# A change to a kernel

A Trainium2 kernel in raw Bass. Each change is traced through the code before it is run; then its result is given, and at the end why.

## The inputs

From the reference program:

~~~python
kernel_name = 'mk_xattn_ffn_d1_seqx_r8_1ece05'
~~~

The reference program's inputs, by name, type and shape:

~~~text
x: float32 [16, 256, 128]
ctx_768: float32 [16, 64, 96]
L0_xattn_Wq: float32 [128, 128]
L0_xattn_bq: float32 [128]
L0_xattn_Wk: float32 [96, 128]
L0_xattn_bk: float32 [128]
L0_xattn_Wv: float32 [96, 128]
L0_xattn_bv: float32 [128]
L0_xattn_Wo: float32 [128, 128]
L0_xattn_bo: float32 [128]
L0_ffn_gate_w: float32 [64, 128]
L0_ffn_gate_bias: float32 [64]
L0_ffn_eg_w: float32 [64, 64, 128]
L0_ffn_eu_w: float32 [64, 64, 128]
L0_ffn_ed_w: float32 [64, 128, 64]
L0_ffn_sg_w: float32 [128, 128]
L0_ffn_su_w: float32 [128, 128]
L0_ffn_sd_w: float32 [128, 128]
~~~

## The kernel

This version passes the check below. Parts that the changes do not touch are left out, as marked.

~~~python
from contextlib import ExitStack
import numpy as np
import concourse.bass as bass
from concourse import mybir
F32 = mybir.dt.float32
BF16 = mybir.dt.bfloat16
I32 = mybir.dt.int32
U32 = mybir.dt.uint32
ALU = mybir.AluOpType
ACT = mybir.ActivationFunctionType
AX = mybir.AxisListType
P = 128
B = 16
TPB = 2
TOK = TPB * P
KV = 64
D = 128
DC = 96
NH = 16
DH = D // NH
HP = NH // 2
VW = 2 * (DH + 1)
E = 64
INTER = 64
G = 8
TOPK = 6
QUAD = 4
SLOTS = 4
PAGES = E + B * TOK * TOPK // P
NQ = PAGES // QUAD
CODE, EXPERT, WEIGHT = D, D + 1, D + 2
PC = D + 3
FILL = B * TOK * TOPK // P // B
FIRST_FILL = PAGES % FILL
FILLS = PAGES // FILL
FILLS_AHEAD = 1 + (E - FIRST_FILL) // FILL + 1
NO_CODE = 1000000
SCALE = 1.0 / float(np.sqrt(DH))
EPS = 1e-5
BIG = 3.0e38
TAKEN = -1.0e38
ROUTE_STEPS = 20
PLACE_STEPS = 21
NCONST = 9
MADE = 12
def build(nc, x, ctx_rows, wq, bq, wk, bk, wv, bv, wo, bo, gate_w, gate_bias, eg, eu, ed, sg, su, sd, out, pages, results):
    with ExitStack() as ctx:
        def sb(name, shape, dt=F32):
            return ctx.enter_context(nc.sbuf_tensor(name, shape, dt))
        def ps(name, cols):
            return ctx.enter_context(nc.psum_tensor(name, [P, cols], F32))
        def sem(name):
            return ctx.enter_context(nc.semaphore(name))
        bank_s = [ps(f"bank_s{j}", 1024) for j in range(TPB)]
        bank_q = ps("bank_q", 512)
        bank_o = ps("bank_o", 512)
        bank_r = ps("bank_r", 512)
        bank_w = ps("bank_w", 512)
        xt_ps = [bank_s[0][:, i * 512:(i + 1) * 512] for i in range(2)]
        gu_ps = [bank_s[1][:, i * 512:(i + 1) * 512] for i in range(2)]
        w_gu = sb("w_gu", [P, E, 2 * INTER])
        w_d = sb("w_d", [INTER, E, D])
        sg_t = sb("sg_t", [D, P])
        su_t = sb("su_t", [D, P])
        sd_t = sb("sd_t", [P, D])
        x_all = sb("x_all", [P, B * TOK])
        xb = sb("xb", [P, B * TPB, D])
        ident = sb("ident", [P, P])
        before = sb("before", [P, P])
        before_h = sb("before_h", [P, P], BF16)
        ones_h = sb("ones_h", [P, P], BF16)
        head_mask = sb("head_mask", [P, NH])
        iota_e = sb("iota_e", [P, E])
        zeros = sb("zeros", [P, E])
        wq_s = sb("wq_s", [D, D])
        wk_s = sb("wk_s", [DC, D])
# ... lines 77 to 115 left out
        sig = sb("sig", [P, TPB, E])
        score = sb("score", [P, TPB, E])
        grp = sb("grp", [P, TPB, G + 4])
        grp_top = sb("grp_top", [P, TPB, 8])
        grp_rep = sb("grp_rep", [P, TPB, G + 4])
        msk = sb("msk", [P, TPB, E + 2])
        msk_rep = sb("msk_rep", [P, TPB, E + 2])
        top = sb("top", [P, TPB, 8])
        top_at = sb("top_at", [P, TPB, 8], U32)
        wsum = sb("wsum", [P, TPB])
        weight = sb("weight", [P, TPB, TOPK])
        chosen = sb("chosen", [P, TPB, E], BF16)
        ranks = sb("ranks", [P, 2, TPB, E])
        fill = sb("fill", [P, E])
        base2 = sb("base2", [P, E])
        next_page = [sb(f"next_page{t}", [P, E]) for t in range(TPB)]
        rank = sb("rank", [P, E])
        filled_to = sb("filled_to", [P, E])
        opens = sb("opens", [P, E])
        jump = sb("jump", [P, E])
        jumped = sb("jumped", [P, E])
        row = sb("row", [P, E])
        move = sb("move", [P, E])
        picked = sb("picked", [P, TOPK, E])
        expert_f = [sb(f"expert_f{t}", [P, TOPK]) for t in range(TPB)]
        place = [sb(f"place{t}", [P, TOPK]) for t in range(TPB)]
        place_i = [sb(f"place_i{t}", [P, TOPK], I32) for t in range(TPB)]
        payload = [sb(f"payload{t}", [P, TOPK, PC]) for t in range(TPB)]
        pg = [sb(f"pg{j}", [P, QUAD, PC]) for j in range(SLOTS)]
        codes = [sb(f"codes{j}", [P, QUAD], I32) for j in range(SLOTS)]
        scales = [sb(f"scales{j}", [P, QUAD]) for j in range(SLOTS)]
        digit = sb("digit", [1, QUAD])
        digits = sb("digits", [1, QUAD])
        expert_i = [sb(f"expert_i{j}", [1, 1], I32) for j in range(SLOTS)]
        spare = sb("spare", [P, 1])
        y_s = [sb(f"y_s{j}", [P, QUAD, D]) for j in range(SLOTS)]
        pxt = [sb(f"pxt{j}", [P, QUAD * P]) for j in range(2)]
        s_act = sb("s_act", [P, QUAD, INTER])
        h_s = [sb(f"h_s{j}", [P, QUAD, INTER]) for j in range(2)]
        h_t = [sb(f"h_t{j}", [INTER, QUAD, P]) for j in range(2)]
        sh_act = sb("sh_act", [P, TOK])
        sh_h = sb("sh_h", [P, TOK])
        routed = sb("routed", [P, TPB, D])
        w_flat = w_gu[:, :, :].rearrange("p e i -> p (e i)")
        ys = [w_flat[:, j * 2 * TOPK * D:(j + 1) * 2 * TOPK * D].rearrange("p (t k h) -> p t k h", t=2, k=TOPK)
              for j in range(SLOTS)]
        x_first, x_rest, const_in, gate_in = sem("x_first"), sem("x_rest"), sem("const_in"), sem("gate_in")
        ctx_in, raw_in, prefilled = sem("ctx_in"), sem("raw_in"), sem("prefilled")
        values_zeroed = sem("values_zeroed")
        silu_loaded = sem("silu_loaded")
        zeroed, made, halved, empty_ready = sem("zeroed"), sem("made"), sem("halved"), sem("empty_ready")
        dve_made, bvrep_ready, bias_done, bias_ready = sem("dve_made"), sem("bvrep_ready"), sem("bias_done"), sem("bias_ready")
        gwt_done, gwt_ready = sem("gwt_done"), sem("gwt_ready")
        st1_done, mv1_done, st2_done, mv2_done = sem("st1_done"), sem("mv1_done"), sem("st2_done"), sem("mv2_done")
        ve_done, rstd_done = sem("ve_done"), sem("rstd_done")
        xc_ready, xn_ready, xt_done, xts_ready = sem("xc_ready"), sem("xn_ready"), sem("xt_done"), sem("xts_ready")
        qkv_done, k_ready, q_ready = sem("qkv_done"), sem("k_ready"), sem("q_ready")
        kexp_ready, vblk_ready = sem("kexp_ready"), sem("vblk_ready")
        negated = sem("negated")
        scores_done, mx_done, shifted, p_ready = sem("scores_done"), sem("mx_done"), sem("shifted"), sem("p_ready")
        pt_done, pt_ready, pv_done = sem("pt_done"), sem("pt_ready"), sem("pv_done")
        rsum_done, o_ready, ot_done, ot_ready = sem("rsum_done"), sem("o_ready"), sem("ot_done"), sem("ot_ready")
        wo_done, x2_done = sem("wo_done"), sem("x2_done")
        x2c_ready, xn2_ready, x2t_done, x2t_ready = sem("x2c_ready"), sem("xn2_ready"), sem("x2t_done"), sem("x2t_ready")
        logit_done, sig_ready, route, chosen_ready = sem("logit_done"), sem("sig_ready"), sem("route"), sem("chosen_ready")
        ranks_done, ranks_ready, placed = sem("ranks_done"), sem("ranks_ready"), sem("placed")
        payload_x, place_ready, code_ready, spared, digits_done, packed = sem("payload_x"), sem("place_ready"), sem("code_ready"), sem("spared"), sem("digits_done"), sem("packed")
        scattered = [sem(f"scattered{t}") for t in range(TPB)]
        wgu_done, wgu_ready, wd_done, wd_ready = sem("wgu_done"), sem("wgu_ready"), sem("wd_done"), sem("wd_ready")
        page_in = [sem(f"page_in{j}") for j in range(SLOTS)]
        y_out = [sem(f"y_out{j}") for j in range(SLOTS)]
        pxt_done, pxt_ready, gu_done, act_ready, h_ready = sem("pxt_done"), sem("pxt_ready"), sem("gu_done"), sem("act_ready"), sem("h_ready")
        ht_done, ht_ready, y_done, y_ready = sem("ht_done"), sem("ht_ready"), sem("y_done"), sem("y_ready")
        sh_gate, sh_silu, sh_up, sh_ready, sh_done, sh_added = (sem("sh_gate"), sem("sh_silu"), sem("sh_up"), sem("sh_ready"),
                                                                sem("sh_done"), sem("sh_added"))
        ys_in = [sem(f"ys_in{j}") for j in range(SLOTS)]
        empty_zeroed, added, summed, out_done = sem("empty_zeroed"), sem("added"), sem("summed"), sem("out_done")
        x_v = x.rearrange("b (t p) h -> p (b t) h", p=P)
        out_v = out.rearrange("b (t p) h -> p (b t) h", p=P)
        eg_v = eg.rearrange("(w j a) i h -> w (a i) j h", j=2, a=2)
        eu_v = eu.rearrange("(w j a) i h -> w (a i) j h", j=2, a=2)
        ed_v = ed.rearrange("(w e) h i -> w h e i", e=4)
        fill_v = pages[FIRST_FILL * P:PAGES * P, :].rearrange("(k p r) c -> k p (r c)", p=P, r=FILL)
        quad_v = pages.rearrange("(q g p) c -> q p g c", g=QUAD, p=P)
        ys_v = results.rearrange("(t p k) h -> p t k h", p=P, k=TOPK)
        def line(ap):
            return ap.rearrange("(a n) -> a n", a=1)
        def col(ap):
            return ap.rearrange("(p a) -> p a", a=1)
        def stages(b):
            if not isinstance(b, int):
                return True, True, True, True, True, True
            return 0 <= b + 2 < B, b + 1 < B, 0 <= b < B, 1 <= b <= B, 2 <= b <= B + 1, 3 <= b
        def phase1(body):
            for b in range(-1, 4):
                body(b, b % 2)
            return range(4, B - 4, 2), range(B - 4, B + 3)
        block = ctx.enter_context(nc.Block())
        @block.sync
        def _(sp):
            def load_ctx(b):
                for half in range(2):
                    sp.dma_start(ctx_s[half * KV:(half + 1) * KV, :], ctx_rows[bass.ds(b, 1), :, :].rearrange(
                        "a s d -> (a s) d")).then_inc(ctx_in, 16)
            def load_raw(w):
                sp.dma_start(raw_w[:, 0:2, :], eg_v[bass.ds(w, 1), :, :, :].rearrange(
                    "a p j h -> (a p) j h")).then_inc(raw_in, 16)
                sp.dma_start(raw_w[:, 2:4, :], eu_v[bass.ds(w, 1), :, :, :].rearrange(
                    "a p j h -> (a p) j h")).then_inc(raw_in, 16)
                sp.dma_start(raw_w[:, 4:6, :].rearrange("p j (e i) -> p (j e) i", e=2), ed_v[
                    bass.ds(w, 1), :, :, :].rearrange("a h e i -> (a h) e i")).then_inc(raw_in, 16)
            def prefill(k):
                sp.wait_ge(prefilled, 16 * (k + 1))
                sp.dma_start(fill_v[bass.ds(k, 1), :, :].rearrange("k p c -> (k p) c"),
                             empty[:, :, :].rearrange("p r c -> p (r c)")).then_inc(prefilled, 16)
            def load_batch(b):
                sp.wait_ge(xt_done, b + 1)
                load_ctx(b + 1)
                sp.wait_ge(wd_done, b + 1)
                load_raw(b)
# ... lines 236 to 253 left out
            with sp.Fori(4, B - 1) as b:
                load_batch(b)
                prefill(b + 4)
            sp.wait_ge(wd_done, B)
            load_raw(B - 1)
            prefill(FILLS - 2)
            prefill(FILLS - 1)
            for t in range(TPB):
                sp.wait_ge(scattered[t], 16 * TOPK * B)
            def load_quads(i, first):
                for j in range(SLOTS):
                    q = i * SLOTS + j
                    if not first:
                        sp.wait_ge(code_ready, q - SLOTS + 1)
                    sp.dma_start(pg[j][:, :, :], quad_v[bass.ds(q, 1), :, :, :].rearrange(
                        "a p g c -> (a p) g c")).then_inc(page_in[j], 16)
            load_quads(0, True)
            with sp.Fori(1, NQ // SLOTS) as i:
                load_quads(i, False)
            for j in range(SLOTS):
                sp.wait_ge(y_out[j], 16 * QUAD * NQ // SLOTS)
            sp.wait_ge(gu_done, NQ)
            def load_results(i, first):
                for j in range(SLOTS):
                    n = i * SLOTS + j
                    if not first:
                        sp.wait_ge(summed, n - SLOTS + 1)
                    sp.dma_start(ys[j], ys_v[:, bass.ds(n * 2, 2), :, :]).then_inc(ys_in[j], 16)
            load_results(0, True)
            with sp.Fori(1, B // SLOTS) as i:
                load_results(i, False)
            sp.wait_ge(out_done, 16 * B)
        @block.gpsimd
        def _(pool):
            pool.memset(ident[:, :], 0.0).then_inc(zeroed, 1)
            pool.memset(before[:, :], 1.0).then_inc(zeroed, 1)
            pool.memset(head_mask[:, :], 1.0).then_inc(zeroed, 1)
            pool.memset(zeros[:, :], 0.0).then_inc(made, 1)
            pool.memset(eps_s[:, :], EPS).then_inc(made, 1)
            pool.memset(minus_half[:, :], -0.5).then_inc(made, 1)
            pool.memset(grp[:, :, G:], BIG).then_inc(made, 1)
            pool.memset(msk[:, :, E:], BIG).then_inc(made, 1)
            pool.wait_ge(zeroed, 3)
            pool.affine_select(out=ident[:, :], in_=ident[:, :], compare_op=ALU.not_equal, fill=1.0, base=0,
                               pattern=[[-1, P]], channel_multiplier=1).then_inc(made, 1)
            pool.affine_select(out=before[:, :], in_=before[:, :], compare_op=ALU.is_ge, fill=0.0, base=-1,
                               pattern=[[1, P]], channel_multiplier=-1).then_inc(made, 1)
            pool.affine_select(out=head_mask[:, :], in_=head_mask[:, :], compare_op=ALU.is_ge, fill=0.0, base=0,
                               pattern=[[-DH, NH]], channel_multiplier=1).then_inc(halved, 1)
            pool.wait_ge(halved, 1)
            pool.affine_select(out=head_mask[:, :], in_=head_mask[:, :], compare_op=ALU.is_ge, fill=0.0, base=DH - 1,
                               pattern=[[DH, NH]], channel_multiplier=-1).then_inc(made, 1)
            pool.iota(iota_e[:, :], [[1, E]], base=0, channel_multiplier=0,
                      allow_small_or_imprecise_dtypes=True).then_inc(made, 1)
            pool.iota(base2[:, :], [[P, E]], base=2 * P, channel_multiplier=0,
                      allow_small_or_imprecise_dtypes=True).then_inc(made, 1)
            for t in range(TPB):
                pool.iota(payload[t][:, :, CODE].bitcast(I32), [[1, TOPK]], base=t * P * TOPK - TOK * TOPK,
                          channel_multiplier=TOPK).then_inc(made, 1)
            pool.memset(v_all[:, :, :, :], 0.0).then_inc(values_zeroed, 1)
            def inverse_deviations(b, side, first, after):
                part = slice(first, after)
                pool.tensor_tensor(ve[:, part], mv[:, part, 1], eps_s[:, part], ALU.add).then_inc(ve_done, 1)
                pool.wait_ge(ve_done, b + 3)
                pool.tensor_tensor(rstd[side][:, part], ve[:, part], minus_half[:, part], ALU.pow).then_inc(rstd_done, 1)
            def centre(n, dst, part, centred):
                pool.tensor_tensor(dst[:, :, :], xb[:, bass.ds(TPB * n, TPB), :], mv[:, part, 0:1].to_broadcast([P, TPB, D]),
                                   ALU.subtract).then_inc(centred, 1)
            of_x, of_x2 = slice(0, TPB), slice(TPB, 2 * TPB)
            def expand_k(n):
                pool.wait_ge(k_ready, n + 1)
                pool.tensor_tensor(k_exp[:, :, :], k_t[:, :].unsqueeze(1).to_broadcast([P, NH, KV]),
                                   head_mask[:, :].unsqueeze(2).to_broadcast([P, NH, KV]),
                                   ALU.mult).then_inc(kexp_ready, 1)
            def wait_payload(n, t):
                pool.wait_ge(place_ready, TPB * n + t + 1)
                pool.wait_ge(payload_x, TPB * n + t + 1)
                pool.wait_ge(prefilled, 16 * (n + FILLS_AHEAD))
                pool.wait_ge(spared, TPB * n + t)
                pool.tensor_tensor(spare[:, :], zeros[:, 0:1], zeros[:, 0:1], ALU.add).then_inc(spared, 1)
            def scatter(t, ks=range(TOPK)):
                for k in ks:
                    pool.indirect_dma_start(out=pages[:, :], out_offset=bass.IndirectOffsetOnAxis(
                        ap=place_i[t][:, k:k + 1], axis=0), in_=payload[t][:, k, :], in_offset=None,
                        bounds_check=PAGES * P - 1, oob_is_err=False).then_inc(scattered[t], 16)
            def body(b, side):
                s0, s1, s2, so, s3, s4 = stages(b)
                if s3:
                    pool.wait_ge(mv2_done, TPB * (b - 1))
                    if not isinstance(b, int) or b >= 4:
                        pool.wait_ge(payload_x, TPB * (b - 3))
                    centre(b - 2, xn2[side], of_x2, x2c_ready)
                if s0:
                    pool.wait_ge(mv1_done, TPB * (b + 3))
                    pool.wait_ge(xt_done, b + 2)
                if s0 or s3:
                    inverse_deviations(b, side, 0 if s0 else TPB, 2 * TPB if s3 else TPB)
                if s3:
                    pool.wait_ge(rstd_done, b + 3)
                    pool.wait_ge(x2c_ready, b - 1)
                    pool.tensor_tensor(xn2[side][:, :, :], xn2[side][:, :, :],
                                       rstd[side][:, of_x2].unsqueeze(2).to_broadcast([P, TPB, D]), ALU.mult).then_inc(xn2_ready, TPB)
                if s0:
                    centre(b + 2, xn, of_x, xc_ready)
                if s1:
                    expand_k(b + 1)
                if s4:
                    wait_payload(b - 3, 0)
                    scatter(0)
                    wait_payload(b - 3, 1)
                    scatter(1)
            pool.wait_ge(mv1_done, TPB)
            inverse_deviations(-2, 0, 0, TPB)
            centre(0, xn, of_x, xc_ready)
            loop, last = phase1(body)
            with pool.Fori(loop.start, loop.stop, loop.step) as b:
                body(b, 0)
                body(b + 1, 1)
            for b in last:
                body(b, b % 2)
            def quads(i):
                for j in range(SLOTS):
                    q = i * SLOTS + j
                    pool.wait_ge(code_ready, q + 1)
                    pool.wait_ge(y_ready, q + 1)
                    pool.wait_ge(spared, q + TPB * B)
                    pool.tensor_tensor(spare[:, :], zeros[:, 0:1], zeros[:, 0:1], ALU.add).then_inc(spared, 1)
                    for g in range(QUAD):
                        pool.indirect_dma_start(out=results[:, :], out_offset=bass.IndirectOffsetOnAxis(
                            ap=codes[j][:, g:g + 1], axis=0), in_=y_s[j][:, g, :], in_offset=None,
                            bounds_check=B * TOK * TOPK - 1, oob_is_err=False).then_inc(y_out[j], 16)
            with pool.Fori(0, NQ // SLOTS) as i:
                quads(i)
        @block.scalar
        def _(act):
            def copy(dst, src):
                return act.activation(dst, src, ACT.Copy)
            def transposed_x(n):
                act.wait_ge(xt_done, n + 1)
                copy(xn_t[:, :], bank_q[:, 0:TOK]).then_inc(xts_ready, 1)
                copy(ctx_t[:, :], bank_q[0:DC, TOK:TOK + P]).then_inc(xts_ready, 1)
            def evacuate_qk(n):
                act.wait_ge(qkv_done, n + 1)
                act.activation(k_t[:, :], bank_q[:, TOK:TOK + KV], ACT.Identity, bias=bk_s[:, 0:1]).then_inc(k_ready, 1)
                act.activation(q_t[:, :], bank_q[:, 0:TOK], ACT.Identity, bias=bqs_s[:, 0:1], scale=SCALE).then_inc(q_ready, 1)
            def transposed_x2(n):
                act.wait_ge(x2t_done, n + 1)
                copy(x2_t[:, :], bank_r[:, 0:TOK]).then_inc(x2t_ready, 1)
                copy(x_all[:, bass.ds(n * TOK, TOK)], bank_r[:, 0:TOK]).then_inc(x2t_ready, 1)
            def exps(b, j):
                if j == 0:
                    act.wait_ge(shifted, b + 1)
                    act.activation(p_s[:, j, :], p_s[:, j, :], ACT.Exp).then_inc(p_ready, 1)
                else:
                    act.wait_ge(negated, b + 1)
                    for h in range(NH):
                        part = slice(h * KV, (h + 1) * KV)
                        last = act.activation(p_s[:, j, part], bank_s[j][:, part], ACT.Exp, bias=minus_max[:, h:h + 1])
                    last.then_inc(p_ready, 1)
            def copy_pt(b, j):
                act.wait_ge(pt_done, TPB * b + j + 1)
                copy(p_t[:, j, :], bank_s[j][:, :]).then_inc(pt_ready, 1)
            def sigmoid_exp(n):
                act.wait_ge(logit_done, n + 1)
                act.activation(sig[:, :, :].rearrange("p t e -> p (t e)"), bank_r[:, TOK:TOK + TPB * E], ACT.Exp,
                               scale=-1.0).then_inc(sig_ready, 1)
# ... lines 420 to 425 left out
            def scale_x(n, side):
                act.wait_ge(xc_ready, n + 1)
                for t in range(TPB):
                    act.activation(xn[:, t, :], xn[:, t, :], ACT.Identity, scale=rstd[side][:, t:t + 1]).then_inc(xn_ready, 1)
            def copy_ranks(n):
                act.wait_ge(ranks_done, n + 1)
                act.wait_ge(placed, PLACE_STEPS * TPB * n)
                copy(ranks[:, :, :, :].rearrange("p a t e -> p (a t e)"), bank_r[:, 0:TOK]).then_inc(ranks_ready, 1)
            def fill_payload(n, side, t):
                act.wait_ge(xn2_ready, TPB * n + t + 1)
                act.wait_ge(scattered[t], 16 * TOPK * n)
                copy(payload[t][:, :, 0:D], xn2[side][:, t, :].unsqueeze(1).to_broadcast([P, TOPK, D])).then_inc(payload_x, 1)
            def gate_up_weights(w):
                act.wait_ge(wgu_done, w + 2)
                copy(w_gu[:, bass.ds(4 * w, 4), :].rearrange("p e (u i) -> p u e i", u=2),
                     bank_w[:, :].rearrange("p (u e i) -> p u e i", u=2, e=4)).then_inc(wgu_ready, 1)
            def down_weights(w):
                act.wait_ge(wd_done, w + 2)
                for a in range(2):
                    copy(w_d[:, bass.ds(4 * w, 4), :].rearrange("p (j a) h -> p j a h", a=2)[:, :, a, :],
                         bank_w[a * INTER:(a + 1) * INTER, 0:2 * P].rearrange("p (j h) -> p j h", j=2)).then_inc(wd_ready, 1)
            def body(b, side):
                s0, s1, s2, so, s3, s4 = stages(b)
                if s1:
                    transposed_x(b + 1)
                if s4:
                    copy_ranks(b - 3)
                    fill_payload(b - 3, 1 - side, 0)
                if s2:
                    exps(b, 0)
                if s1:
                    evacuate_qk(b + 1)
                if s2:
                    exps(b, 1)
                if s3:
                    transposed_x2(b - 2)
                if so:
                    act.wait_ge(ot_done, b)
                    copy(o_t[:, :], bank_o[:, 0:TOK]).then_inc(ot_ready, 1)
                if s3:
                    sigmoid_exp(b - 2)
                if s2:
                    copy_pt(b, 0)
                if s1:
                    evacuate_v(b + 1)
                if s4:
                    fill_payload(b - 3, 1 - side, 1)
                if s2:
                    copy_pt(b, 1)
                if s0:
                    scale_x(b + 2, side)
                if s2:
                    gate_up_weights(b)
                    down_weights(b)
# ... lines 480 to 495 left out
            def page_x(q, j):
                act.wait_ge(pxt_done, q + 1)
                copy(pxt[j % 2][:, :], xt_ps[j % 2]).then_inc(pxt_ready, 1)
            def page_result(i, j, first):
                act.wait_ge(y_done, i * SLOTS + j + 1)
                if not first:
                    act.wait_ge(y_out[j], 16 * QUAD * i)
                act.wait_ge(code_ready, i * SLOTS + j + 1)
                for g in range(QUAD):
                    scaled = act.activation(y_s[j][:, g, :], bank_o[:, g * D:(g + 1) * D], ACT.Identity,
                                            scale=scales[j][:, g:g + 1])
                scaled.then_inc(y_ready, 1)
            def quads(i, first, last):
                for j in range(SLOTS):
                    q = i * SLOTS + j
                    act.wait_ge(gu_done, q + 1)
                    if not (first and j == 0):
                        act.wait_ge(h_ready, q)
                    act.activation(s_act[:, :, :], gu_ps[j % 2].rearrange("p (g u i) -> p g u i", g=QUAD, u=2)[:, :, 0, :],
                                   ACT.Silu).then_inc(act_ready, 1)
                    if j == 0:
                        act.wait_ge(sh_gate, i + 1)
                        act.activation(sh_act[:, :], bank_r[:, 0:TOK], ACT.Silu).then_inc(sh_silu, 1)
                    if j + 1 < SLOTS:
                        page_x(q + 1, j + 1)
                    elif not last:
                        page_x(q + 1, 0)
                    if j > 0:
                        page_result(i, j - 1, first)
                page_result(i, SLOTS - 1, first)
            act.activation(sh_act[:, 0:1], zeros[:, 0:1], ACT.Silu).then_inc(silu_loaded, 1)
            act.wait_ge(silu_loaded, 1)
            page_x(0, 0)
            quads(0, True, False)
            with act.Fori(1, NQ // SLOTS - 1) as i:
                quads(i, False, False)
            quads(NQ // SLOTS - 1, False, True)
            def store(n):
                act.wait_ge(summed, n + 1)
                act.dma_start(out_v[:, bass.ds(n * TPB, TPB), :], xb[:, bass.ds(n * TPB, TPB), :]).then_inc(out_done, 16)
# ... lines 536 to 538 left out
        def _(dve):
            dve.memset(empty[:, :, :], 0.0).then_inc(empty_zeroed, 1)
            dve.wait_ge(empty_zeroed, 1)
            dve.memset(empty[:, :, CODE:CODE + 1].bitcast(I32), NO_CODE).then_inc(empty_ready, 1)
            dve.wait_ge(made, MADE)
            dve.memset(fill[:, :], 0.0)
# ... lines 545 to 548 left out
            def x_tile(i):
                return xb[:, bass.ds(i, 1), :].rearrange("p t h -> p (t h)")
            def stats(n, t, st, st_done):
                dve.bn_stats(st[:, t, :], x_tile(TPB * n + t)).then_inc(st_done, 1)
            def aggregate(st, mv, mv_done):
                for t in range(TPB):
                    dve.bn_aggr(mv[:, t, :], st[:, t, :]).then_inc(mv_done, 1)
            def maxima(b, j):
                dve.wait_ge(scores_done, TPB * b + j + 1)
                dve.tensor_reduce(mx[:, j, :], bank_s[j][:, :].rearrange("p (h k) -> p h k", k=KV), AX.X,
                                  ALU.max).then_inc(mx_done, 1)
            def shift(b):
                dve.wait_ge(mx_done, TPB * b + 1)
                dve.tensor_tensor(p_s[:, 0, :].rearrange("p (h k) -> p h k", k=KV),
                                  bank_s[0][:, :].rearrange("p (h k) -> p h k", k=KV),
                                  mx[:, 0, :].unsqueeze(2).to_broadcast([P, NH, KV]), ALU.subtract).then_inc(shifted, 1)
            def negate(b):
                dve.wait_ge(mx_done, TPB * (b + 1))
                dve.tensor_scalar(minus_max[:, :], mx[:, 1, :], -1.0, None, ALU.mult).then_inc(negated, 1)
            def routing(n, fillers):
                at = {}
                def chained(name, ins):
                    at[name] = len(at) + 1
                    ins.then_inc(route, 1)
                def after(name):
                    dve.wait_ge(route, n * ROUTE_STEPS + at[name])
                def filler():
                    if fillers:
                        fillers.pop(0)()
                flat = lambda t: t[:, :, :].rearrange("p t e -> p (t e)")
                dve.wait_ge(sig_ready, n + 1)
                chained("one_more", dve.tensor_scalar(flat(sig), flat(sig), 1.0, None, ALU.add))
                filler()
                after("one_more")
# ... lines 583 to 585 left out
                chained("score", dve.tensor_tensor(score[:, :, :], score[:, :, :],
                                                   gb_s[:, :].unsqueeze(1).to_broadcast([P, TPB, E]), ALU.add))
                after("score")
                chained("groups", dve.tensor_reduce(grp[:, :, 0:G], score[:, :, :].rearrange("p t (g e) -> p t g e", g=G),
# ... lines 590 to 610 left out
                after(("top", 1))
                chained("sum", dve.tensor_reduce(wsum[:, :], top[:, :, 8 - TOPK:8], AX.X, ALU.add))
                for t in range(TPB):
                    chained(("chosen", t), dve.match_replace(msk_rep[:, t, :], top[:, t, :], msk[:, t, :], -BIG))
                    chained(("index", t), dve.max_index(top_at[:, t, :], top[:, t, :], msk[:, t, :]))
                after("sum")
                chained("divisor", dve.tensor_scalar(wsum[:, :], wsum[:, :], 1e-8, None, ALU.add))
                after(("chosen", 1))
                dve.tensor_scalar(chosen[:, :, :], msk_rep[:, :, 0:E], TAKEN, None, ALU.is_lt).then_inc(chosen_ready, 1)
                after("divisor")
                chained("factor", dve.reciprocal(wsum[:, :], wsum[:, :]))
                after("factor")
                chained("weight", dve.tensor_tensor(weight[:, :, :], top[:, :, 8 - TOPK:8],
                                                    wsum[:, :].unsqueeze(2).to_broadcast([P, TPB, TOPK]), ALU.mult))
                assert len(at) == ROUTE_STEPS
            def find_places(n, t):
                at = {}
                base = PLACE_STEPS * (TPB * n + t)
                def chained(name, ins):
                    at[name] = len(at) + 1
                    ins.then_inc(placed, 1)
                def after(name):
                    dve.wait_ge(placed, base + at[name])
                dve.wait_ge(ranks_ready, n + 1)
                if not (isinstance(n, int) and n == 0 and t == 0):
                    dve.wait_ge(placed, base - TOPK)
                chained("filled_to", dve.tensor_tensor(filled_to[:, :], ranks[:, 1, t, :], fill[:, :], ALU.add))
                chained("rank", dve.tensor_tensor(rank[:, :], ranks[:, 0, t, :], fill[:, :], ALU.add))
                dve.wait_ge(scattered[t], 16 * TOPK * n)
                chained("expert", dve.tensor_copy(payload[t][:, :, EXPERT].bitcast(U32), top_at[:, t, 8 - TOPK:8]))
                chained("expert_f", dve.tensor_copy(expert_f[t][:, :], top_at[:, t, 8 - TOPK:8]))
                after("filled_to")
                chained("opens", dve.tensor_scalar(opens[:, :], filled_to[:, :], float(P), None, ALU.is_gt))
                chained("weight", dve.tensor_copy(payload[t][:, :, WEIGHT], weight[:, t, :]))
                code = payload[t][:, :, CODE].bitcast(I32)
                chained("code", dve.tensor_scalar(code, code, TOK * TOPK, None, ALU.add))
                after("rank")
                chained("row_here", dve.scalar_tensor_tensor(out=row[:, :], in0=rank[:, :], scalar=-2.0 * P, in1=base2[:, :],
                                                             op0=ALU.add, op1=ALU.add))
                after("opens")
                chained("pages", dve.tensor_tensor_scan(next_page[t][:, :], opens[:, :], zeros[:, :],
                                                        next_page[1 - t][:, E - 1:E], ALU.add, ALU.add))
                chained("fill", dve.scalar_tensor_tensor(out=fill[:, :], in0=opens[:, :], scalar=-float(P),
                                                         in1=filled_to[:, :], op0=ALU.mult, op1=ALU.add))
                after("pages")
                chained("jump", dve.scalar_tensor_tensor(out=jump[:, :], in0=next_page[t][:, :], scalar=float(P),
# ... lines 657 to 660 left out
                chained("move", dve.scalar_tensor_tensor(out=move[:, :], in0=jump[:, :], scalar=float(P), in1=opens[:, :],
                                                         op0=ALU.add, op1=ALU.mult))
                after("jumped")
                chained("row", dve.tensor_tensor(row[:, :], row[:, :], jumped[:, :], ALU.add))
                after("move")
                chained("base2", dve.tensor_tensor(base2[:, :], base2[:, :], move[:, :], ALU.add))
                after("row")
                for k in range(TOPK):
                    chained(("pick", k), dve.scalar_tensor_tensor(
                        out=picked[:, k, :], in0=iota_e[:, :], scalar=expert_f[t][:, k:k + 1], in1=row[:, :],
                        op0=ALU.is_equal, op1=ALU.mult, accum_out=place[t][:, k:k + 1]))
                assert len(at) == PLACE_STEPS
            def places_to_int(n, t):
                dve.wait_ge(placed, PLACE_STEPS * (TPB * n + t + 1))
                dve.tensor_copy(place_i[t][:, :], place[t][:, :]).then_inc(place_ready, 1)
            pv = bank_o[:, 0:TPB * HP * VW].rearrange("p (h e) -> p h e", e=DH + 1)
            def sum_inverse(b):
                dve.wait_ge(pv_done, b + 1)
                dve.reciprocal(rsum[:, :], pv[:, :, DH]).then_inc(rsum_done, 1)
            def divide_by_sum(b):
                dve.wait_ge(rsum_done, b + 1)
                dve.tensor_tensor(o_s[:, :, :], pv[:, :, 0:DH], rsum[:, :].unsqueeze(2).to_broadcast([P, TPB * NH, DH]),
                                  ALU.mult).then_inc(o_ready, 1)
            def add_attention(b):
                dve.wait_ge(wo_done, b + 1)
                xt = xb[:, bass.ds(TPB * b, TPB), :]
                dve.tensor_tensor(xt, bank_o[:, TOK:2 * TOK].rearrange("p (t h) -> p t h", h=D), xt, ALU.add).then_inc(x2_done, 1)
            def residual_stats(n):
                for t in range(TPB):
                    stats(n, t, st2, st2_done)
            def first_stats(n, t):
                if t == 0:
                    dve.wait_ge(mv1_done, TPB * n)
                stats(n, t, st1, st1_done)
            def body(b, side):
                s0, s1, s2, so, s3, s4 = stages(b)
                if s3:
                    dve.wait_ge(x2_done, b - 1)
                if s2:
                    maxima(b, 0)
                if s3:
                    residual_stats(b - 2)
                    dve.wait_ge(st2_done, TPB * (b - 1))
                    dve.wait_ge(rstd_done, b + 2)
                if s0:
                    dve.wait_ge(st1_done, TPB * (b + 3))
                    dve.wait_ge(xc_ready, b + 2)
                if s2:
                    shift(b)
                    maxima(b, 1)
                if s3:
                    aggregate(st2, mv2, mv2_done)
                if s0:
                    aggregate(st1, mv1, mv1_done)
                if s2:
                    negate(b)
                if s4:
                    find_places(b - 3, 0)
                if so:
                    sum_inverse(b - 1)
                if s4:
                    places_to_int(b - 3, 0)
                if so:
                    divide_by_sum(b - 1)
                if s4:
                    find_places(b - 3, 1)
                nothing = lambda: None
                fillers = [(lambda: places_to_int(b - 3, 1)) if s4 else nothing, nothing,
                           (lambda: add_attention(b - 1)) if so else nothing, nothing]
                if not isinstance(b, int) or b + 3 < B:
                    fillers += [lambda: first_stats(b + 3, 0), nothing, lambda: first_stats(b + 3, 1)]
                if s3:
                    routing(b - 2, fillers)
                for step in fillers:
                    step()
# ... lines 736 to 741 left out
            dve.wait_ge(const_in, 16 * NCONST)
            dve.tensor_scalar(bqs_s[:, :], bq_s[:, :], SCALE, None, ALU.mult).then_inc(dve_made, 1)
            dve.tensor_scalar(bv_rep[:, :], wo_s[:, :], 0.0, bv_s[:, 0:1], ALU.mult, ALU.add).then_inc(bvrep_ready, 1)
            dve.wait_ge(bias_done, 1)
            dve.tensor_tensor(bias_s[:, :], bank_o[:, 0:D], bo_s[:, :], ALU.add).then_inc(bias_ready, 1)
            dve.wait_ge(values_zeroed, 1)
            dve.memset(v_all[0:KV, :, :, DH:DH + 1], 1.0)
# ... lines 749 to 759 left out
            def pack_experts(i, j, n):
                dve.wait_ge(page_in[j], 16 * (i + 1))
                if not (isinstance(n, int) and n == 0):
                    dve.wait_ge(packed, n)
                dve.tensor_tensor(digits[:, :], pg[j][0:1, :, EXPERT].bitcast(I32), digit[:, :], ALU.mult).then_inc(digits_done, 1)
                dve.wait_ge(digits_done, n + 1)
                with nc.allow_low_precision(reason="whole numbers below 2 ** 24 are exact in float32"):
                    dve.tensor_reduce(expert_i[j][:, :], digits[:, :], AX.X, ALU.add).then_inc(packed, 1)
            def quads(i, first, last):
                for j in range(SLOTS):
                    q = i * SLOTS + j
                    dve.wait_ge(act_ready, q + 1)
                    dve.tensor_tensor(h_s[j % 2][:, :, :], gu_ps[j % 2].rearrange("p (g u i) -> p g u i", g=QUAD, u=2)[:, :, 1, :],
                                      s_act[:, :, :], ALU.mult).then_inc(h_ready, 1)
                    if not first:
                        dve.wait_ge(y_out[j], 16 * QUAD * i)
                    dve.tensor_copy(scales[j][:, :], pg[j][:, :, WEIGHT])
                    dve.tensor_copy(codes[j][:, :], pg[j][:, :, CODE].bitcast(I32)).then_inc(code_ready, 1)
                    if j + 1 < SLOTS:
                        pack_experts(i, j + 1, q + 1)
                    elif not last:
                        pack_experts(i + 1, 0, q + 1)
                    if j == 2:
                        dve.wait_ge(sh_silu, i + 1)
                        dve.wait_ge(sh_up, i + 1)
                        dve.tensor_tensor(sh_h[:, :], bank_r[:, TOK:2 * TOK], sh_act[:, :], ALU.mult).then_inc(sh_ready, 1)
                    dve.wait_ge(ht_done, q + 1)
                    for a in range(2):
                        copied = dve.tensor_copy(h_t[j % 2][:, :, :].rearrange("p (g a) t -> p g a t", a=2)[:, :, a, :],
                                               bank_q[a * INTER:(a + 1) * INTER, 0:QUAD // 2 * P].rearrange(
                                                   "p (g t) -> p g t", t=P))
                    copied.then_inc(ht_ready, 1)
                dve.wait_ge(sh_done, i + 1)
                xt = xb[:, bass.ds(TPB * i, TPB), :]
                dve.tensor_tensor(xt, bank_w[:, 0:TOK].rearrange("p (t h) -> p t h", h=D), xt, ALU.add).then_inc(sh_added, 1)
            pack_experts(0, 0, 0)
            quads(0, True, False)
            with dve.Fori(1, NQ // SLOTS - 1) as i:
                quads(i, False, False)
            quads(NQ // SLOTS - 1, False, True)
            dve.wait_ge(sh_added, B)
            def combine(i, first):
                for j in range(SLOTS):
                    n = i * SLOTS + j
                    dve.wait_ge(ys_in[j], 16 * (i + 1))
                    if not (first and j == 0):
                        dve.wait_ge(summed, n)
                    dve.tensor_reduce(routed[:, :, :], ys[j].rearrange("p t k h -> p t h k"), AX.X, ALU.add).then_inc(added, 1)
                    dve.wait_ge(added, n + 1)
                    xt = xb[:, bass.ds(TPB * n, TPB), :]
                    dve.tensor_tensor(xt, routed[:, :, :], xt, ALU.add).then_inc(summed, 1)
            combine(0, True)
            with dve.Fori(1, B // SLOTS) as i:
                combine(i, False)
        @block.tensor
        def _(pe):
            def transposes(outs, ins, done):
                for o, i in zip(outs, ins):
                    k = i.shape[0]
                    last = pe.transpose(o, i, ident[0:k, 0:k])
                last.then_inc(done, 1)
            def mm(dst, w, v):
                return pe.matmul(dst, w, v, start=True, stop=True)
# ... lines 823 to 834 left out
            def transpose_x2(n, side):
                pe.wait_ge(xn2_ready, TPB * (n + 1))
                pe.wait_ge(ranks_ready, n)
                transposes([bank_r[:, t * P:(t + 1) * P] for t in range(TPB)], [xn2[side][:, t, :] for t in range(TPB)], x2t_done)
# ... lines 839 to 848 left out
            def gate_up_weights(w, slots):
                pe.wait_ge(raw_in, 48 * (w + 1))
                pe.wait_ge(wd_ready, 2 * w)
                transposes([bank_w[:, i * P:(i + 1) * P] for i in range(len(slots))], [raw_w[:, s, :] for s in slots], wgu_done)
            def down_weights(w):
                pe.wait_ge(wgu_ready, w + 2)
                transposes([bank_w[:, i * P:(i + 1) * P] for i in range(2)], [raw_w[:, 4 + i, :] for i in range(2)], wd_done)
            def scores(b, j):
                pe.wait_ge(q_ready, b + 1)
                pe.wait_ge(kexp_ready, b + 1)
                if not (isinstance(b, int) and b == 0):
                    pe.wait_ge(pt_ready, TPB * (b - 1) + j + 1)
                for half in range(2):
# ... lines 862 to 864 left out
            def transpose_p(b, j):
                pe.wait_ge(p_ready, TPB * b + j + 1)
                transposes([bank_s[j][:, a * P:(a + 1) * P] for a in range(HP)],
                           [p_s[:, j, a * P:(a + 1) * P] for a in range(HP)], pt_done)
# ... lines 869 to 875 left out
            def body(b, side):
                s0, s1, s2, so, s3, s4 = stages(b)
                if s1:
                    transpose_x(b + 1)
                if s4:
                    count_choosers(b - 3)
                if so:
                    pe.wait_ge(vblk_ready, 2 * b)
                    pe.wait_ge(x2_done, b - 1)
                    values(b - 1, 0)
                if s1:
                    project(b + 1)
                if so:
                    values(b - 1, 1).then_inc(pv_done, 1)
                if s3:
                    transpose_x2(b - 2, side)
                if so:
                    pe.wait_ge(o_ready, b)
                    o_flat = o_s[:, :, :].rearrange("p h d -> p (h d)")
                    transposes([bank_o[:, t * P:(t + 1) * P] for t in range(TPB)],
                               [o_flat[:, t * P:(t + 1) * P] for t in range(TPB)], ot_done)
                if s2:
                    transpose_p(b, 0)
                if s3:
                    logits(b - 2)
                if so:
                    pe.wait_ge(ot_ready, b)
                    for t in range(TPB):
                        y = bank_o[:, TOK + t * D:TOK + (t + 1) * D]
                        pe.matmul(y, ident[:, :], bias_s[:, :], start=True, stop=False)
                        last = pe.matmul(y, o_t[:, t * P:(t + 1) * P], wo_s[:, :], start=False, stop=True)
                    last.then_inc(wo_done, 1)
                if s2:
                    transpose_p(b, 1)
                if s1:
                    scores(b + 1, 0)
                    scores(b + 1, 1)
                if s2:
                    gate_up_weights(b + 1, (0, 1, 2, 3))
                    down_weights(b + 1)
# ... lines 916 to 931 left out
            def page_x(i, j):
                pe.wait_ge(page_in[j], 16 * (i + 1))
                transposes([xt_ps[j % 2][:, g * P:(g + 1) * P] for g in range(QUAD)], [pg[j][:, g, 0:D] for g in range(QUAD)],
                           pxt_done)
            def experts(j):
                v = nc.values_load(expert_i[j][0:1, 0:1], engines=(mybir.EngineType.PE,), min_val=0, max_val=E ** QUAD - 1,
                                   skip_runtime_bounds_check_because="it packs four results of max_index over E experts")
                return [(v // E ** g) % E for g in range(QUAD)]
            def gate_up(q, j, e):
# ... lines 941 to 945 left out
            def transpose_h(q, j, first):
                pe.wait_ge(h_ready, q + 1)
                if not first:
                    pe.wait_ge(ht_ready, q)
                transposes([bank_q[:, g * P:(g + 1) * P] for g in range(QUAD // 2)],
                           [h_s[j % 2][:, 2 * g:2 * g + 2, :].rearrange("p g i -> p (g i)") for g in range(QUAD // 2)], ht_done)
            def down(q, j, e, first):
                pe.wait_ge(ht_ready, q + 1)
                if not first:
                    pe.wait_ge(y_ready, q)
                for g in range(QUAD):
# ... lines 957 to 959 left out
            def quads(i, first, last):
                cols = bass.ds(i * TOK, TOK)
                q = i * SLOTS
                e = {0: experts(0)}
                for j in range(SLOTS):
                    gate_up(q + j, j, e[j])
                    if j == 0:
                        mm(bank_r[:, 0:TOK], sg_t[:, :], x_all[:, cols]).then_inc(sh_gate, 1)
                    if first and j == 1:
                        down(q, 0, e[0], True)
                    if j == 1:
                        pe.wait_ge(sh_silu, i + 1)
                        mm(bank_r[:, TOK:2 * TOK], su_t[:, :], x_all[:, cols]).then_inc(sh_up, 1)
                    if j + 1 < SLOTS:
                        page_x(i, j + 1)
                    elif not last:
                        page_x(i + 1, 0)
                    if j > 0 and not (first and j == 1):
                        down(q + j - 1, j - 1, e[j - 1], False)
                    if j + 1 < SLOTS or not last:
                        pe.wait_ge(packed, q + j + 2)
                    transpose_h(q + j, j, first and j == 0)
                    if j + 1 < SLOTS:
                        e[j + 1] = experts(j + 1)
                pe.wait_ge(sh_ready, i + 1)
                if not first:
                    pe.wait_ge(sh_added, i)
                for t in range(TPB):
                    end = mm(bank_w[:, t * D:(t + 1) * D], sh_h[:, t * P:(t + 1) * P], sd_t[:, :])
                end.then_inc(sh_done, 1)
                down(q + SLOTS - 1, SLOTS - 1, e[SLOTS - 1], False)
            pe.wait_ge(pt_ready, TPB * B)
            pe.wait_ge(x2_done, B)
            pe.wait_ge(ranks_ready, B)
            pe.wait_ge(wd_ready, 2 * (B + 1))
            pe.wait_ge(packed, 1)
            page_x(0, 0)
            quads(0, True, False)
            with pe.Fori(1, NQ // SLOTS - 1) as i:
                quads(i, False, False)
            quads(NQ // SLOTS - 1, False, True)
INPUTS = ["x", "ctx_768", "L0_xattn_Wq", "L0_xattn_bq", "L0_xattn_Wk", "L0_xattn_bk", "L0_xattn_Wv", "L0_xattn_bv",
          "L0_xattn_Wo", "L0_xattn_bo", "L0_ffn_gate_w", "L0_ffn_gate_bias", "L0_ffn_eg_w", "L0_ffn_eu_w",
          "L0_ffn_ed_w", "L0_ffn_sg_w", "L0_ffn_su_w", "L0_ffn_sd_w"]
def kernel(**inputs):
    import concourse.bacc as bacc
    from concourse.bass_utils import run_bass_kernel_spmd
    nc = bacc.Bacc("TRN2", target_bir_lowering=False, num_devices=1)
    arrays, args = {}, []
    for name in INPUTS:
        a = np.ascontiguousarray(inputs[name])
        arrays[f"in_{name}"] = a
        args.append(nc.dram_tensor(f"in_{name}", a.shape, mybir.dt.from_np(a.dtype), kind="ExternalInput").ap())
    args.append(nc.dram_tensor("out_x", (B, TOK, D), F32, kind="ExternalOutput").ap())
    args.append(nc.dram_tensor("pages", (PAGES * P, PC), F32, kind="Internal").ap())
    args.append(nc.dram_tensor("results", (B * TOK * TOPK, D), F32, kind="Internal").ap())
    build(nc, *args)
    return run_bass_kernel_spmd(nc, [arrays], core_ids=[0]).results[0]["out_x"]
~~~

## The check

Each version is built for the chip and then run in the instruction-level simulator with its race detector on. The run must end, and the outputs must be finite and agree with the reference within bounds. A version can fail by a data race, a semaphore race, a deadlock, NaN or inf, wrong values, a read of memory that it has not written, or a refusal by the build. The simulator fills memory that was never written with NaN and refuses most reads of bytes that still belong to an earlier tile.

## Change 1, to the kernel above

~~~diff
--- before.py
+++ after.py
@@ -34,7 +34,7 @@
 FIRST_FILL = PAGES % FILL
 FILLS = PAGES // FILL
 FILLS_AHEAD = 1 + (E - FIRST_FILL) // FILL + 1
-NO_CODE = 1000000
+NO_CODE = B * TOK * TOPK
 SCALE = 1.0 / float(np.sqrt(DH))
 EPS = 1e-5
 BIG = 3.0e38
@@ -147,7 +147,6 @@
         digit = sb("digit", [1, QUAD])
         digits = sb("digits", [1, QUAD])
         expert_i = [sb(f"expert_i{j}", [1, 1], I32) for j in range(SLOTS)]
-        spare = sb("spare", [P, 1])
         y_s = [sb(f"y_s{j}", [P, QUAD, D]) for j in range(SLOTS)]
         pxt = [sb(f"pxt{j}", [P, QUAD * P]) for j in range(2)]
         s_act = sb("s_act", [P, QUAD, INTER])
@@ -179,7 +178,7 @@
         x2c_ready, xn2_ready, x2t_done, x2t_ready = sem("x2c_ready"), sem("xn2_ready"), sem("x2t_done"), sem("x2t_ready")
         logit_done, sig_ready, route, chosen_ready = sem("logit_done"), sem("sig_ready"), sem("route"), sem("chosen_ready")
         ranks_done, ranks_ready, placed = sem("ranks_done"), sem("ranks_ready"), sem("placed")
-        payload_x, place_ready, code_ready, spared, digits_done, packed = sem("payload_x"), sem("place_ready"), sem("code_ready"), sem("spared"), sem("digits_done"), sem("packed")
+        payload_x, place_ready, code_ready, digits_done, packed = sem("payload_x"), sem("place_ready"), sem("code_ready"), sem("digits_done"), sem("packed")
         scattered = [sem(f"scattered{t}") for t in range(TPB)]
         wgu_done, wgu_ready, wd_done, wd_ready = sem("wgu_done"), sem("wgu_ready"), sem("wd_done"), sem("wd_ready")
         page_in = [sem(f"page_in{j}") for j in range(SLOTS)]
@@ -197,7 +196,7 @@
         ed_v = ed.rearrange("(w e) h i -> w h e i", e=4)
         fill_v = pages[FIRST_FILL * P:PAGES * P, :].rearrange("(k p r) c -> k p (r c)", p=P, r=FILL)
         quad_v = pages.rearrange("(q g p) c -> q p g c", g=QUAD, p=P)
-        ys_v = results.rearrange("(t p k) h -> p t k h", p=P, k=TOPK)
+        ys_v = results[0:B * TOK * TOPK, :].rearrange("(t p k) h -> p t k h", p=P, k=TOPK)
         def line(ap):
             return ap.rearrange("(a n) -> a n", a=1)
         def col(ap):
@@ -285,6 +284,7 @@
             sp.wait_ge(out_done, 16 * B)
         @block.gpsimd
         def _(pool):
+            limit = pool.alloc_register("limit")
             pool.memset(ident[:, :], 0.0).then_inc(zeroed, 1)
             pool.memset(before[:, :], 1.0).then_inc(zeroed, 1)
             pool.memset(head_mask[:, :], 1.0).then_inc(zeroed, 1)
@@ -329,13 +329,13 @@
                 pool.wait_ge(place_ready, TPB * n + t + 1)
                 pool.wait_ge(payload_x, TPB * n + t + 1)
                 pool.wait_ge(prefilled, 16 * (n + FILLS_AHEAD))
-                pool.wait_ge(spared, TPB * n + t)
-                pool.tensor_tensor(spare[:, :], zeros[:, 0:1], zeros[:, 0:1], ALU.add).then_inc(spared, 1)
-            def scatter(t, ks=range(TOPK)):
-                for k in ks:
+                if not isinstance(n, int):
+                    pool.reg_alu(limit, n, PAGES * P - 1, ALU.add)
+            def scatter(n, t):
+                for k in range(TOPK):
                     pool.indirect_dma_start(out=pages[:, :], out_offset=bass.IndirectOffsetOnAxis(
-                        ap=place_i[t][:, k:k + 1], axis=0), in_=payload[t][:, k, :], in_offset=None,
-                        bounds_check=PAGES * P - 1, oob_is_err=False).then_inc(scattered[t], 16)
+                        ap=place_i[t][:, k:k + 1], axis=0), in_=payload[t][:, k, :],
+                        in_offset=None, bounds_check=None if k or isinstance(n, int) else limit, oob_is_err=False).then_inc(scattered[t], 16)
             def body(b, side):
                 s0, s1, s2, so, s3, s4 = stages(b)
                 if s3:
@@ -359,9 +359,9 @@
                     expand_k(b + 1)
                 if s4:
                     wait_payload(b - 3, 0)
-                    scatter(0)
+                    scatter(b - 3, 0)
                     wait_payload(b - 3, 1)
-                    scatter(1)
+                    scatter(b - 3, 1)
             pool.wait_ge(mv1_done, TPB)
             inverse_deviations(-2, 0, 0, TPB)
             centre(0, xn, of_x, xc_ready)
@@ -376,12 +376,11 @@
                     q = i * SLOTS + j
                     pool.wait_ge(code_ready, q + 1)
                     pool.wait_ge(y_ready, q + 1)
-                    pool.wait_ge(spared, q + TPB * B)
-                    pool.tensor_tensor(spare[:, :], zeros[:, 0:1], zeros[:, 0:1], ALU.add).then_inc(spared, 1)
+                    pool.reg_alu(limit, i, NO_CODE + P, ALU.add)
                     for g in range(QUAD):
                         pool.indirect_dma_start(out=results[:, :], out_offset=bass.IndirectOffsetOnAxis(
-                            ap=codes[j][:, g:g + 1], axis=0), in_=y_s[j][:, g, :], in_offset=None,
-                            bounds_check=B * TOK * TOPK - 1, oob_is_err=False).then_inc(y_out[j], 16)
+                            ap=codes[j][:, g:g + 1], axis=0), in_=y_s[j][:, g, :],
+                            in_offset=None, bounds_check=None if g else limit, oob_is_err=False).then_inc(y_out[j], 16)
             with pool.Fori(0, NQ // SLOTS) as i:
                 quads(i)
         @block.scalar
@@ -1012,6 +1011,6 @@
         args.append(nc.dram_tensor(f"in_{name}", a.shape, mybir.dt.from_np(a.dtype), kind="ExternalInput").ap())
     args.append(nc.dram_tensor("out_x", (B, TOK, D), F32, kind="ExternalOutput").ap())
     args.append(nc.dram_tensor("pages", (PAGES * P, PC), F32, kind="Internal").ap())
-    args.append(nc.dram_tensor("results", (B * TOK * TOPK, D), F32, kind="Internal").ap())
+    args.append(nc.dram_tensor("results", (B * TOK * TOPK + P, D), F32, kind="Internal").ap())
     build(nc, *args)
     return run_bass_kernel_spmd(nc, [arrays], core_ids=[0]).results[0]["out_x"]
~~~

### Trace

**Step 1. The diff in order.**
- `NO_CODE` goes from 1000000 to `B * TOK * TOPK` = 16·256·6 = 24576. It is written into `empty[..CODE]`.
- The `spare` tile and the `spared` semaphore are removed.
- `ys_v` is cut to `results[0:24576]`.
- A Pool register `limit` is allocated.
- `wait_payload` loses the `spared` wait and the tiny add. For a loop value of `n` it gains `reg_alu(limit, n, PAGES * P - 1, ADD)`.
- `scatter(n, t)` uses `bounds_check=limit` only for k = 0 in the loop, and `None` otherwise.
- `quads` on Pool loses the spare add and gains `limit = i + NO_CODE + P`. The check is `limit` for g = 0 and `None` for g = 1..3.
- `results` grows by P rows to 24704.

**Step 2. Sizes.** PAGES = 64 + 24576/128 = 256 and PAGES·P = 32768. FILL = 12, FIRST_FILL = 4, FILLS = 21. NQ = 64, so each Pool slot runs 16 trips. SBUF shrinks by one [P,1] tile, so space only falls.

**Step 3. Can an unchecked scatter into `pages` leave the tensor?** `place` is the row chosen from `rank`, `base2` and `jumped`. Expert e opens at page e: `base2` = 128e + 256, minus 2P, plus rank. Later pages come from `next_page`, one per overflow. At most 64 + 192 = 256 pages exist by count, so the last row is 32767. Part of `find_places` is left out, but its arithmetic is unchanged. The old bound of 32767 would silently have dropped a larger row, and a dropped row would have left a result row unwritten that `ys_v` reads. The passing code therefore had no row above the bound, and rows are not negative for real choices. Nothing needs dropping here.

**Step 4. Loop values of `limit` for `pages`.** The loop covers b = 4..11, so n = 1..9 over both bodies. `limit` = 32768 for n = 1 and 32776 for n = 9, a little above the last legal row. Every real index is at most 32767, so the looser bound admits nothing outside.

**Step 5. Codes in the results scatter.** Payload codes start at `t·768 − 1536 + 6p + k`, and `code` adds 1536 once per batch. For n = 0, t = 0 the first is 0. For n = 15, t = 1 the last is 15·1536 + 768 + 762 + 5 = 24575. Empty slots carry 24576. The new tensor has rows 0..24703, so row 24576 exists. `limit` is 24704 at i = 0 and 24719 at i = 15, and all codes lie below. The unchecked g = 1..3 accesses are in range. The sentinel must be written before it is read: `memset(empty[..CODE]..., NO_CODE)` raises `empty_ready`, and prefill copies it. Pages 0..3 are not prefilled. They must be filled by real rows, exactly as before, and this change does not alter what is read there.

**Step 6. Can a dump row reach the output?** `combine` reads through `ys_v`, now rows 0..24575. The slice keeps (t p k) = 32·128·6 = 24576, so the rearrange divides. Row 24576 is never read. The values dumped there come from zero rows with `scales` = 0, so they are finite.

**Step 7. Does the repeated row 24576 make a race?** Empty slots total 32768 − 24576 = 8192. Within one DMA many partitions name row 24576, and four DMAs per quad plus neighbouring quads are in flight with no wait between them. Formerly they were all dropped by the bound. The Trainium skill's DMA page says that for a plain indirect copy with a repeated index each write goes out and one lands, and that two DMAs on one queue are not ordered. Physically this is a write-write overlap on a row that nobody reads, so values cannot suffer. Whether the detector flags it depends on whether it resolves data-dependent rows per descriptor. The old code ran prefill writes on SP beside Pool scatters into `pages[:, :]`, so whole-tensor treatment across queues was not applied. Row-precise tracking would flag the new overlap, while leaving indirect rows untracked would not. The printed lines do not decide it, so this stays the main risk.

**Step 8. What did `spared` close?** The chain was: wait for the previous spare add, then add into `spare`. It ordered the adds on `spare` among themselves. The waits on `place_ready`, `payload_x`, `prefilled`, `code_ready` and `y_ready` all remain in front of the DMAs. For n = 1, t = 0 they are `place_ready ≥ 3`, `payload_x ≥ 3` and `prefilled ≥ 16·(1 + FILLS_AHEAD)`, with FILLS_AHEAD = 1 + 60//12 + 1 = 7. No other printed engine waits on `spared`. The sequencer performs any wait before issuing a DMA, so `place_i`, `payload` and `codes` are complete at issue.

**Step 9. Reuse of sources.** `payload[t]` is rewritten by ScalarE after `scattered[t] ≥ 16·TOPK·n`, and the DVE parts wait for the same count. Six DMAs each add 16, so n = 1 needs 96, which is still delivered. `place_i[t]` is rewritten by `places_to_int`, after a `find_places` that waited on `scattered[t]`. `y_s` and `codes` wait for `y_out[j] ≥ 64·i`; four DMAs of 16 give 64 per trip. The counts hold, since an in-range index does not change the increment.

**Step 10. Register use.** Is `limit` written while a DMA still needs it? `reg_alu` and the DMA dispatch run in order on the same Pool sequencer, and a later change could only swap one loose bound for another. `limit` is set before its first use in the loop branch. Integer `n` in the unrolled parts uses `None`, so no unset register is read. `quads` sets it before every g = 0. Passing a loop expression to `reg_alu` and a register to `bounds_check` looks legal; no printed line refuses it.

**Step 11. Other names.** `scatter` has two call sites and both pass (n, t). `zeros` is still written and used by the scan and the Silu load. `MADE` = 12 is unaffected.

**Step 12. Weighing.** No wait, count, index range or read value breaks. The riskiest new access is the unordered repeated write of row 24576. Its effect on values is closed by `ys_v = results[0:B * TOK * TOPK, :]`, and its standing as a race rests on how finely the detector sees indirect rows. A data race is the runner-up, followed by a refusal of the register bound. The forecast is a pass.

Verdict before the run: it passes the check (chance of passing: 66 in 100).

### Result

The version failed with a data race.

~~~text
RaceCondition: Single-core race (core 0)
WRITE(results) without proper synchronization with prior op WRITE(results) that updates y_out0 to 32, but this WRITE only waited on y_out0 >= 0. Both are SDMA packets (numbered per (queue, engine) ring, over the whole run, in the order their producers registered them): prior is packets on SWDGE queue 0 (qPoolDynamic) engines 0,1,2,3,4,5,6,7,8,9,10,11,12,13,14,15 (#193 on engine 0); current is packets on SWDGE queue 0 (qPoolDynamic) engines 0,1,2,3,4,5,6,7,8,9,10,11,12,13,14,15 (#195 on engine 0): the two DMAs spray these bytes over their engines differently (or the simulator does not know whic [cut]
Prior Instruction I-949 :  PL DMACopy out=[dt.float32@results_set:[[128, 24704], [1, 128]]] in=[dt.float32@y_s0_set+128:[[512, 128], [1, 128]], dt.int32@codes0_set+1:[[4, 128], [1, 1]], R[Pool_last_index_947]] queue=qPoolDynamic mode=Copy oob_is_err=False cce_op=AluOpType.bypass single_packet=False ant_dge_precooked=False  update:S[y_out0]+=16
Current Instruction I-955 :  PL DMACopy out=[dt.float32@results_set:[[128, 24704], [1, 128]]] in=[dt.float32@y_s0_set+384:[[512, 128], [1, 128]], dt.int32@codes0_set+3:[[4, 128], [1, 1]], R[Pool_last_index_953]] queue=qPoolDynamic mode=Copy oob_is_err=False cce_op=AluOpType.bypass single_packet=False ant_dge_precooked=False  update:S[y_out0]+=16
~~~

## Trying a fix

Step 7 found this fault. Rows without a token in pages 1 and 3 all carry code 24576, so I-949 (g = 1) and I-955 (g = 3) write it unordered. The message is cut after the spray. A repair must give every DMA in flight its own dump rows.

~~~diff
--- before.py
+++ after.py
@@ -35,5 +35,5 @@
 FILLS = PAGES // FILL
 FILLS_AHEAD = 1 + (E - FIRST_FILL) // FILL + 1
-NO_CODE = B * TOK * TOPK
+NO_CODE = B * TOK * TOPK + SLOTS * QUAD * P
 SCALE = 1.0 / float(np.sqrt(DH))
 EPS = 1e-5
@@ -43,5 +43,5 @@
 PLACE_STEPS = 21
 NCONST = 9
-MADE = 12
+MADE = 13
 def build(nc, x, ctx_rows, wq, bq, wk, bk, wv, bv, wo, bo, gate_w, gate_bias, eg, eu, ed, sg, su, sd, out, pages, results):
     with ExitStack() as ctx:
@@ -145,4 +145,5 @@
         codes = [sb(f"codes{j}", [P, QUAD], I32) for j in range(SLOTS)]
         scales = [sb(f"scales{j}", [P, QUAD]) for j in range(SLOTS)]
+        dump_rows = sb("dump_rows", [P, SLOTS * QUAD], I32)
         digit = sb("digit", [1, QUAD])
         digits = sb("digits", [1, QUAD])
@@ -308,4 +309,6 @@
             pool.iota(base2[:, :], [[P, E]], base=2 * P, channel_multiplier=0,
                       allow_small_or_imprecise_dtypes=True).then_inc(made, 1)
+            pool.iota(dump_rows[:, :], [[P, SLOTS * QUAD]], base=B * TOK * TOPK,
+                      channel_multiplier=1).then_inc(made, 1)
             for t in range(TPB):
                 pool.iota(payload[t][:, :, CODE].bitcast(I32), [[1, TOPK]], base=t * P * TOPK - TOK * TOPK,
@@ -774,5 +777,6 @@
                         dve.wait_ge(y_out[j], 16 * QUAD * i)
                     dve.tensor_copy(scales[j][:, :], pg[j][:, :, WEIGHT])
-                    dve.tensor_copy(codes[j][:, :], pg[j][:, :, CODE].bitcast(I32)).then_inc(code_ready, 1)
+                    dve.tensor_tensor(codes[j][:, :], pg[j][:, :, CODE].bitcast(I32),
+                                      dump_rows[:, j * QUAD:(j + 1) * QUAD], ALU.min).then_inc(code_ready, 1)
                     if j + 1 < SLOTS:
                         pack_experts(i, j + 1, q + 1)
@@ -1012,5 +1016,5 @@
     args.append(nc.dram_tensor("out_x", (B, TOK, D), F32, kind="ExternalOutput").ap())
     args.append(nc.dram_tensor("pages", (PAGES * P, PC), F32, kind="Internal").ap())
-    args.append(nc.dram_tensor("results", (B * TOK * TOPK + P, D), F32, kind="Internal").ap())
+    args.append(nc.dram_tensor("results", (NO_CODE, D), F32, kind="Internal").ap())
     build(nc, *args)
     return run_bass_kernel_spmd(nc, [arrays], core_ids=[0]).results[0]["out_x"]
~~~

The minimum keeps real codes up to 24575 and turns 26624 into rows 24576 to 26623, one per slot, g and partition. Reuse a trip later follows y_out[j] through code_ready. All values are exact in float32, and limit stays above them. The new table costs 64 bytes per partition and one more increment of made. A left-out wait on made, or a race hidden behind this one, is the remaining risk. A pass is likely. Chance of passing: 84 in 100.

The patched version passed the check.

The run confirms that distinct dump rows end the reported race; the patched version was not run on a chip. It cures the fault and keeps the four DMAs of a quad unordered. "A repair must give every DMA in flight its own dump rows" is too strong: dropping the sentinels also would do. How pages 1 and 3 got sentinels rests on left-out lines. The price is 2048 unread rows, a table, and a minimum in place of the copy of the codes in each quad.

## Why change 1 failed

The rule comes from the message: two DMAs on the Pool queue that write the same bytes of `results`, with no wait between them, are a race. Before the change, the bound 24575 dropped code 1000000.

On a chip only the checker's complaint remains (not run). The Trainium skill's DMA page says repeated rows leave one writer's data, but `ys_v = results[0:B * TOK * TOPK, :]` never reads that row.

The trace in hindsight. Step 7 found the exact overlap, then left it open: "The printed lines do not decide it". It had itself argued that whole-tensor treatment was not applied. That left row tracking or no tracking, and the forecast took the lenient one without support. An unread row is harmless to values, but the stated check fails a version for a data race whether or not the bytes are read later; step 12 let the value argument outweigh this.

Step 5 asserted that pages 0..3 "must be filled by real rows". `base2` gives each expert its own first page, which stays part empty below 128 choices. That pages 0..3 are never prefilled was also not established by `fill_v` alone.

Step 4 miscounted: b = 4..11 gives n = 1..8, so the last `limit` is 32775, not 32776. The conclusion there survives. Steps 3 and 5 call the accesses with `bounds_check=None` unchecked, but the message shows I-949 (g = 1) with a register `Pool_last_index_947`, so its name suggests that a last index is still passed; row 24576 lies within the enlarged tensor, so it would not be dropped. Step 8's view of `spared` agrees with the patched version, which also lacks it and passes.

To carry over. When a scatter's out-of-bounds sentinel becomes an in-range dump row, check whether two DMAs in flight can both name that row. That nobody reads it answers the question of values, not this checker's rule on unordered writes.
